# Causal attention block with layer norm and top-2 mixture of experts

A Trainium2 kernel in raw Bass, and a series of changes to it. Each change is traced through the code, then its result is given.

The kernel runs causal attention over 8 batches of four 128-row tiles, normalises the result into `rows`, and sends each row to its two chosen experts. The Vector engine computes two slots for every row; Pool scatters the rows into the DRAM tensor `slots` with indirect DMAs. The expert phase walks 71 slot tiles in bodies of 8: SP loads a tile, PE transposes and multiplies it, Activation applies the nonlinearity, the Vector engine weighs the result into a ring of 16, and Pool scatters it into `returned`. The tile numbers of the first 25 tiles come from a first table, the other 46 from `rest_table` once all batches are routed. Counting semaphores order the five instruction streams, and the last steps add each row's two results, normalise the sum and store the output.

## The inputs

The reference program's inputs, by name, type and shape:

~~~text
L0_attn_embeddings: float32 [8, 512, 128]
L0_attn_W_Q: float32 [128, 128]
L0_attn_W_K: float32 [128, 128]
L0_attn_W_V: float32 [128, 128]
L0_ffn_gate_w: float32 [128, 8]
L0_ffn_gate_b: float32 [8]
L0_ffn_w1: float32 [8, 128, 512]
L0_ffn_b1: float32 [8, 512]
L0_ffn_w2: float32 [8, 512, 128]
L0_ffn_b2: float32 [8, 128]
L0_ffn_ln_g: float32 [128]
L0_ffn_ln_b: float32 [128]
~~~

## The kernel

This version passes the check below. Parts that the changes do not touch are left out, as marked.

~~~python
from contextlib import ExitStack
import concourse.bass as bass
from concourse import mybir
F32 = mybir.dt.float32
F16 = mybir.dt.float16
BF16 = mybir.dt.bfloat16
I32 = mybir.dt.int32
U32 = mybir.dt.uint32
U8 = mybir.dt.uint8
ALU = mybir.AluOpType
ACT = mybir.ActivationFunctionType
AX = mybir.AxisListType
P = 128
FIRST = 4
UNROLL = 8
LAG = 4
W1_LAG = 3
AHEAD = 3
W1_AHEAD = 2
TEMPERATURE = 0.9
EPS = 1e-5
BSCALE = 64.0
MASKED = -1e30
RSQRT_MAGIC = float(0x5F3759DF)
def moe_block(nc, emb, W_Q, W_K, W_V, gate_w, gate_b, w1, b1, w2, b2, ln_g, ln_b, out):
    B, S, D = emb.shape
    E, _, F = w1.shape
    TB = S // P
    NT = B * TB
    N = NT * P
    FC = F // P
    TOPK = 2
    SCALE = float(D) ** -0.5
    assert D == P and TB == 4 and E == 8
    PARTS = (4, 6, 7, 8)
    NP = len(PARTS)
    REGION = N + P
    SLOTS = REGION * E + (E - 1) * P
    J = N * TOPK // P + E - 1
    FULL = FIRST * TB * TOPK - (E - 1)
    WHOLE = [b * TB * TOPK + E - 1 for b in PARTS]
    REST = J - FULL
    BODIES = -(-J // UNROLL)
    LAST = J - (BODIES - 1) * UNROLL
    BOUND = FULL // UNROLL
    PADS_IN = BOUND - 1
    BLOCKS = 2 * E - 1
    ROW = D + 2
    GATE, BACK = D, D + 1
    slots = nc.dram_tensor("slots", [SLOTS, ROW], F32, kind="Internal").ap()
    returned = nc.dram_tensor("returned", [TOPK * N + BLOCKS * P, D], F32, kind="Internal").ap()
    ctx = ExitStack()
    with ctx:
        def sb(name, shape, dt=F32):
            return ctx.enter_context(nc.sbuf_tensor(name, shape, dt))
        def sem(name):
            return ctx.enter_context(nc.semaphore(name))
        ident = sb("ident", [P, P])
        ident_b = sb("ident_b", [P, P], BF16)
        mask = sb("mask", [P, P], BF16)
        before = sb("before", [P, P], F16)
        ones_h = sb("ones_h", [P, P], F16)
        ones = sb("ones", [P, NP * E])
        eps = sb("eps", [P, 1])
        unused = sb("unused", [P, 1])
        expert_id = sb("expert_id", [P, E])
        first_place = sb("first_place", [P, E])
        tile_start = sb("tile_start", [1, REST])
        x = sb("x", [P, NT, D])
        wq, wk, wv = (sb(n, [P, D]) for n in ("wq", "wk", "wv"))
        wqkT = sb("wqkT", [P, 2 * D])
        mqk = sb("mqk", [P, D])
        xT = sb("xT", [P, S])
        gT = sb("gT", [P, S])
        v = sb("v", [P, TB, D])
        OFF = [P * i * (i + 1) // 2 for i in range(TB + 1)]
        probs = sb("probs", [P, OFF[TB]])
        probsT = sb("probsT", [P, OFF[TB]])
        negmax = sb("negmax", [P, NT])
        rowsum = sb("rowsum", [P, NT])
        rinv = sb("rinv", [P, TB])
        z = sb("z", [P, TB, D])
# ... lines 83 to 86 left out
        xnT = sb("xnT", [P, S])
        rows = sb("rows", [P, TOPK, NT, ROW])
        gw = sb("gw", [P, E])
        gb = sb("gb", [P, E])
# ... lines 91 to 94 left out
        topi = sb("topi", [P, TB, E], U32)
        gap = sb("gap", [P, NT])
        egap = sb("egap", [P, NT])
        chosen = sb("chosen", [P, 2, TOPK, TB, E], F16)
        both = sb("both", [P, 2, TB + 1, E], F16)
        running = sb("running", [P, 2, E])
        place = sb("place", [P, TB * E])
        picked_place = sb("picked_place", [P, TOPK, TB * E])
        slot_f = sb("slot_f", [P, TOPK * TB])
        slot_of = sb("slot_of", [P, B, TOPK * TB], U32)
        count = sb("count", [1, E])
        totals = sb("totals", [1, NP * E])
# ... lines 107 to 116 left out
        found = sb("found", [1, REST], I32)
        pad_at = sb("pad_at", [1, E], I32)
        expert_of = sb("expert_of", [1, LAG + J + 2], I32)
        row_of = sb("row_of", [1, J], I32)
# ... lines 121 to 124 left out
        LO = 32
# ... lines 126 to 130 left out
        RING = 4
# ... lines 132 to 137 left out
        Y_RING = 16
        y = x[:, 0:Y_RING, :]
        EARLY = 4 * TB
        pair = sb("pair", [P, TOPK, NT, D])
        sum_stats = sb("sum_stats", [P, NT, 6])
        sum_moments = sb("sum_moments", [P, NT, 2])
        sum_var, sum_tmp = sb("sum_var", [P, NT]), sb("sum_tmp", [P, NT])
        sum_rstd, sum_shift = sb("sum_rstd", [P, NT]), sb("sum_shift", [P, NT])
        bank = [ctx.enter_context(nc.psum_tensor(f"bank{i}", [P, 512], F32)) for i in range(8)]
        A0, A1, S01, S2, S3, T0, T1, O = bank
# ... lines 148 to 150 left out
        def psT(s):
            return ps_of_step[(s - AHEAD) % 4][:, 0:P]
        def psY(s):
            return ps_of_step[(s + LAG) % 4][:, P:P + D]
# ... lines 155 to 166 left out
        v_psum, v_ready = sem("v_psum"), sem("v_ready")
        scores_psum, negmax_ready = sem("scores_psum"), sem("negmax_ready")
        probs_ready = sem("probs_ready")
        pT_psum, pT_ready = sem("pT_psum"), sem("pT_ready")
        attn_psum, attn_read = sem("attn_psum"), sem("attn_read")
        xn_ready, xnT_psum, xnT_ready = sem("xn_ready"), sem("xnT_psum"), sem("xnT_ready")
        rstd_ready, rows_copied = sem("rstd_ready"), [sem(f"rows_copied{b}") for b in range(B)]
        logits_psum, logits_read = sem("logits_psum"), sem("logits_read")
        gap_ready, egap_ready = sem("gap_ready"), sem("egap_ready")
        both_ready = sem("both_ready")
        route_psum, route_read = sem("route_psum"), sem("route_read")
        dispatch_ready, numbers_ready = sem("dispatch_ready"), sem("numbers_ready")
        pads_known = sem("pads_known")
        dispatched = [sem(f"dispatched{g}") for g in range(2)]
        padded_out = sem("padded_out")
        emptied = sem("emptied")
        bias_loaded, bias_ready = sem("bias_loaded"), sem("bias_ready")
        b1_psum, b1_ready = sem("b1_psum"), sem("b1_ready")
        slot_loaded = [sem(f"slot_loaded{s}") for s in range(UNROLL)]
        slot_read = sem("slot_read")
        wait_held = sem("wait_held")
        w1_ready = sem("w1_ready")
        w1_loaded = [sem(f"w1_loaded{s}") for s in range(UNROLL)]
        first_psum, step_done = sem("first_psum"), sem("step_done")
        slotT_ready, h_ready, y_ready = sem("slotT_ready"), sem("h_ready"), sem("y_ready")
# ... lines 192 to 198 left out
        NCONST, FIRST_CONST = 13 + B, 4
        UNITS = 3
        UNIT = [(0, 1), (2,), (3,)]
        block = ctx.enter_context(nc.Block())
        def xn(t):
            return rows[:, 0, t, 0:D]
        def returns_to(end):
            return [16 * len(range(s, end, Y_RING)) for s in range(Y_RING)]
        LOAD_AT = {b: WHOLE[0] + 14 + b for b in range(4)} | {b: WHOLE[1] + 10 + b for b in (4, 5)}
        LN_B_AT = WHOLE[0] - 3
        HEAD_AT, TAIL_AT, UNITS_A_TILE = 49, 59, 2
        NORM_AT = ((0, 57), (1, 69))
        LAST_ACT = TB // 2
        ROOTS = ((4, 6), (6, 7), (4, 5), (5, 6), (7, 8), (7, 8), (6, 7))
        def root_tiles(r):
            return slice(ROOTS[r][0] * TB, ROOTS[r][1] * TB)
        def units(tail):
            return (4 if tail else 3) * EARLY // TB + 3
        @block.sync
        def _(sp):
            emb_t = emb.rearrange("b (t p) d -> b p t d", p=P)
            def load_x(b):
                sp.dma_start(x[:, b * TB:(b + 1) * TB, :], emb_t[b]).then_inc(x_loaded[b], 16)
            def copy_rows(b):
                tiles = slice(b * TB, (b + 1) * TB)
                sp.wait_ge(xn_ready, b + 1)
                sp.dma_start(rows[:, 1, tiles, 0:D], rows[:, 0, tiles, 0:D]).then_inc(rows_copied[b], 16)
            def fill_pads(e, at):
                sp.dma_start(slots[bass.ds(at, P), :], empty[:, e, :]).then_inc(padded_out, 16)
            def pad_rows():
                sp.wait_ge(pads_known, 1)
                _, at = nc.values_load_multi_w_load_instructions(
                    pad_at[0:1, :], engines=[mybir.EngineType.SP], min_val=0, max_val=SLOTS - P,
                    skip_runtime_bounds_check_because="a region has room for a tile behind its last row")
                return at
            def tile_rows(first, n):
                _, at = nc.values_load_multi_w_load_instructions(
                    row_of[0:1, bass.ds(first, n)], engines=[mybir.EngineType.SP], min_val=0, max_val=SLOTS - P,
                    skip_runtime_bounds_check_because="table_link() computes a tile's first row")
                return at
            def tile_experts(first, n):
                _, e = nc.values_load_multi_w_load_instructions(
                    expert_of[0:1, bass.ds(LAG + first, n)], engines=[mybir.EngineType.SP], min_val=0, max_val=E - 1,
                    skip_runtime_bounds_check_because="table_link() computes 0 .. E - 1")
                return e
            def load_w1(j, e):
                sp.wait_ge(step_done, j - UNROLL + 1)
                sp.dma_start(w1_now[:, j % UNROLL, :], w1[bass.ds(e, 1)].rearrange("a p f -> (a p) f")).then_inc(w1_loaded[j % UNROLL], 16)
            def load_slots(s, at):
                sp.dma_start(slot_x[:, s, :], slots[bass.ds(at, P), :]).then_inc(slot_loaded[s], 16)
            def load_pair(b):
                for k in range(TOPK):
                    sp.dma_start(pair[:, k, b * TB:(b + 1) * TB, :],
                                 returned[k * N + b * S:k * N + (b + 1) * S, :].rearrange("(p t) d -> p t d", p=P)).then_inc(pair_loaded[b], 16)
            def wait_whole(n):
                for r, done in enumerate(returns_to(WHOLE[n])):
                    sp.wait_ge(y_returned[r], done)
            load_x(0)
# ... lines 257 to 271 left out
                sp.dma_start(w1_all[:, e, :], w1[e]).then_inc(ew_loaded, 16)
                sp.dma_start(w2_all[:, e * FC * D:(e + 1) * FC * D].rearrange("p (c d) -> p c d", c=FC),
                             w2[e].rearrange("(c p) d -> p c d", p=P)).then_inc(ew_loaded, 16)
            sp.wait_ge(const_ready, NCONST)
            sp.dma_start(slots[REGION * E:SLOTS, :].rearrange("(j p) w -> p j w", p=P), empty[:, E:BLOCKS, :]).then_inc(emptied, 16)
            for b in range(B - 2):
                copy_rows(b)
            sp.wait_ge(numbers_ready, 1)
            first_rows = tile_rows(0, UNROLL)
            sp.wait_ge(dispatched[0], 16 * TOPK * FIRST * TB)
            for s, at in enumerate(first_rows):
                if s == AHEAD + 1:
                    sp.wait_ge(pT_ready, (B - 1) * UNITS + 1)
                elif s == AHEAD + 2:
                    sp.wait_ge(pT_ready, B * UNITS)
                elif s == AHEAD + 3:
                    copy_rows(B - 2)
                load_slots(s, at)
            def body(i):
                tiles = LAST if isinstance(i, int) and i == BODIES - 1 else UNROLL
                at = tile_rows(i * UNROLL, tiles)
                late = isinstance(i, int) and i >= BOUND
                pads = pad_rows() if i == PADS_IN else []
                first_w1 = max(i * UNROLL - W1_LAG, BOUND * UNROLL) if late else 0
                experts = tile_experts(first_w1, i * UNROLL + tiles - W1_LAG - first_w1) if late else []
                for s in range(tiles):
                    j = i * UNROLL + s
                    sp.wait_ge(slot_read, j - (UNROLL - 1))
                    sp.sem_inc(wait_held, 1)
                    if isinstance(i, int) and j == FULL:
                        sp.wait_ge(dispatched[1], 16 * TOPK * (B - FIRST) * TB)
                        sp.wait_ge(padded_out, 16 * E)
                        sp.wait_ge(emptied, 16)
                    load_slots(s, at[s])
                    if i == PADS_IN:
                        fill_pads(s, pads[s])
                    if j == UNROLL + AHEAD - 1:
                        copy_rows(B - 1)
                    if late and j - W1_LAG >= BOUND * UNROLL:
                        load_w1(j - W1_LAG, experts[j - W1_LAG - first_w1])
                    for b, at_j in LOAD_AT.items():
                        if isinstance(i, int) and j == at_j:
                            if b in (0, FIRST):
                                wait_whole(0 if b < FIRST else 1)
                            load_pair(b)
            for i in range(1, BOUND):
                body(i)
            sp.wait_ge(numbers_ready, 2)
            for i in range(BOUND, BODIES):
                body(i)
            for k, e in enumerate(tile_experts(J - W1_LAG, W1_LAG)):
                load_w1(J - W1_LAG + k, e)
            wait_whole(2)
            load_pair(B - 2)
            wait_whole(3)
            load_pair(B - 1)
            out_p = out.rearrange("b (t p) d -> p (b t) d", p=P)
            sp.wait_ge(res_ready, EARLY // 2)
            sp.dma_start(out_p[:, 0:EARLY, :], pair[:, 1, 0:EARLY, :]).then_inc(stored, 16)
            for b, parts in ((4, 1), (5, 1), (7, 1), (6, 2)):
                sp.wait_ge(late_ready[b], parts)
                sp.dma_start(out_p[:, b * TB:(b + 1) * TB, :], pair[:, 1, b * TB:(b + 1) * TB, :]).then_inc(stored, 16)
            sp.wait_ge(stored, 16 * 5)
        @block.tensor
        def _(pe):
            def transpose_x(b):
                pe.wait_ge(x_loaded[b], 16)
                if b:
                    pe.wait_ge(v_ready, b)
                for t in range(TB):
                    m = nc.tensor.transpose(A0[:, t * P:(t + 1) * P], x[:, b * TB + t, :], ident[:])
                m.then_inc(xT_psum, 1)
            def project_g(b):
                pe.wait_ge(xT_ready, b + 1)
                nc.tensor.matmul(A0[:], mqk[:], xT[:], start=True, stop=True).then_inc(g_psum, 1)
            def project_v(b):
                pe.wait_ge(g_ready, b + 1)
                for t in range(TB):
                    m = nc.tensor.matmul(A0[:, t * P:(t + 1) * P], xT[:, t * P:(t + 1) * P], wv[:], start=True, stop=True)
                m.then_inc(v_psum, 1)
            def scores(b):
                pe.wait_ge(g_ready, b + 1)
                if b:
                    pe.wait_ge(probs_ready, b * UNITS)
                for u in range(UNITS):
                    for i in UNIT[u]:
                        nc.tensor.matmul(score[i], gT[:, i * P:(i + 1) * P], xT[:, 0:(i + 1) * P], start=True, stop=False)
                        m = nc.tensor.matmul(score[i][:, i * P:(i + 1) * P], ident_b[:], mask[:], start=False, stop=True)
                    m.then_inc(scores_psum, 1)
            def transpose_probs(b, u):
                bk = (T0, T1, T0)[u]
                pe.wait_ge(probs_ready, b * UNITS + (u + 1))
                if u == 2:
                    pe.wait_ge(pT_ready, b * UNITS + 1)
                elif u == 0 and b:
                    pe.wait_ge(pT_ready, b * UNITS)
                o0 = OFF[UNIT[u][0]]
                for i in UNIT[u]:
# ... lines 370 to 373 left out
            def weigh_values(b, u):
                pe.wait_ge(pT_ready, b * UNITS + (u + 1))
                if u == 0:
                    pe.wait_ge(v_ready, b + 1)
                    if b:
                        pe.wait_ge(attn_read, b)
                for i in UNIT[u]:
                    for j in range(i + 1):
                        o = OFF[i] + j * P
                        m = nc.tensor.matmul(O[:, i * P:(i + 1) * P], probsT[:, o:o + P], v[:, j, :],
                                             start=(j == 0), stop=(j == i))
                if u == UNITS - 1:
                    m.then_inc(attn_psum, 1)
            def transpose_xn(b):
                pe.wait_ge(xn_ready, b + 1)
                if b:
                    pe.wait_ge(logits_read, b)
                    pe.wait_ge(route_read, b)
                else:
                    pe.wait_ge(b1_ready, 1)
                for t in range(TB):
# ... lines 395 to 412 left out
            def transpose_slots(i, s):
                pe.wait_ge(slot_loaded[s], i * 16 + 16)
                if not isinstance(i, int) or i * UNROLL + s - AHEAD >= LAG + 4:
                    pe.wait_ge(y_ready, i * UNROLL + (s - AHEAD - LAG - 3))
                return nc.tensor.transpose(psT(s), slot_x[:, s, 0:D], ident[:])
            def step(b):
# ... lines 419 to 434 left out
                if b == B - 1:
                    pe.wait_ge(v_ready, B)
                    pe.wait_ge(pT_ready, B * UNITS)
                    for s in range(AHEAD):
                        transpose_slots(0, s).then_inc(first_psum, 1)
# ... lines 440 to 465 left out
            def one_hot(e):
                return by_expert[:].bitcast(U8)[:, bass.ds(e[1], 2 * P)].bitcast(F16)
            def expand(i, s, late):
                pe.wait_ge(slotT_ready, i * UNROLL + (s + 1))
                if late:
                    pe.wait_ge(w1_loaded[s], (i - BOUND) * 16 + 16)
                else:
                    pe.wait_ge(w1_ready, i * UNROLL + (s + 1))
# ... lines 474 to 496 left out
            def body(i, first=False, late=False, last=False):
                tiles = LAST if last else UNROLL
                e = expert_numbers(i * UNROLL, tiles)
                for s in range(tiles):
                    if s + AHEAD < tiles:
                        transpose_slots(i, s + AHEAD)
                    elif not last:
                        transpose_slots(i + 1, s + AHEAD - UNROLL)
                    if not first or s >= LAG:
                        contract(i * UNROLL + s - LAG, (s - LAG) % UNROLL, e[s])
                    if not first and s == 3:
                        pe.wait_ge(route_read, B)
                    expand(i, s, late)
                    if first and s == 0:
                        prefix_sums(B - 2)
                    if first and s == 2:
                        transpose_xn(B - 1)
                    if first and s == 3:
                        gate(B - 1)
                    if first and s == 5:
                        prefix_sums(B - 1)
# ... lines 518 to 528 left out
        def _(act):
            def copy_g(b):
                act.wait_ge(g_psum, b + 1)
                nc.scalar.activation(gT[:], A0[:], ACT.Copy).then_inc(g_ready, 1)
            def copy_v(b):
                act.wait_ge(v_psum, b + 1)
                nc.scalar.activation(v[:].rearrange("p t d -> p (t d)"), A0[:], ACT.Copy).then_inc(v_ready, 1)
            def copy_xnT(b):
                act.wait_ge(xnT_psum, b + 1)
                nc.scalar.activation(xnT[:], A1[:], ACT.Copy).then_inc(xnT_ready, 1)
            def copy_probsT(b, u):
                act.wait_ge(pT_psum, b * UNITS + (u + 1))
                a, n = OFF[UNIT[u][0]], OFF[UNIT[u][-1] + 1] - OFF[UNIT[u][0]]
                nc.scalar.activation(probsT[:, a:a + n], (T0, T1, T0)[u][:, 0:n], ACT.Copy).then_inc(pT_ready, 1)
            def normalise_x(b):
                act.wait_ge(rstd_ready, b + 1)
# ... lines 545 to 547 left out
            def exponentials(b):
                for u in range(UNITS):
                    act.wait_ge(negmax_ready, b * UNITS + (u + 1))
                    for i in UNIT[u]:
                        col = slice(b * TB + i, b * TB + i + 1)
# ... lines 553 to 555 left out
            def copy_xT(b):
                act.wait_ge(xT_psum, b + 1)
                nc.scalar.activation(xT[:], A0[:], ACT.Copy).then_inc(xT_ready, 1)
            def gate_tanh(b):
                tiles = slice(b * TB, (b + 1) * TB)
                act.wait_ge(gap_ready, b + 1)
                nc.scalar.activation(egap[:, tiles], gap[:, tiles], ACT.Tanh, scale=0.5 / TEMPERATURE).then_inc(egap_ready, 1)
# ... lines 563 to 599 left out
            def take_w1(s, e):
                nc.scalar.activation(w1_now[:, s % UNROLL, :], w1_all[:, bass.ds(e, 1), :].rearrange("p a f -> p (a f)"),
                                     ACT.Copy).then_inc(w1_ready, 1)
# ... lines 603 to 610 left out
            def scale_and_shift(k):
                return nc.scalar.activation(pair[:, 1, k, :], pair[:, 0, k, :], ACT.Identity,
                                            bias=sum_shift[:, k:k + 1], scale=sum_rstd[:, k:k + 1])
            def normalise(second, first, end):
                act.wait_ge(moments_ready, second + 1)
                for t in range(first, end, 2):
                    scale_and_shift(t)
                    scale_and_shift(t + 1).then_inc(res_ready if second else normed, 1)
            def take_root(r):
                act.wait_ge(aggregated, r + 1)
# ... lines 621 to 628 left out
            def body(i, first=False, last=False):
                tiles = LAST if last else UNROLL
                late = isinstance(i, int) and i >= BOUND
                n = tiles + W1_AHEAD if not isinstance(i, int) or i < BOUND - 1 else tiles
                e = expert_numbers(i * UNROLL + LAG, n)
                for s in range(tiles):
                    if not late and s + W1_AHEAD < n:
                        take_w1(s + W1_AHEAD, e[s + W1_AHEAD])
                    gelu(i * UNROLL + s, s, act.snap(e[s] * FC))
                    if first and s == 0:
                        normalise_x(B - 1)
                    if first and s == 2:
                        copy_xnT(B - 1)
                    if first and s == 4:
                        gate_tanh(B - 1)
                    if isinstance(i, int):
                        for second, at in NORM_AT:
                            t = 2 * (i * UNROLL + s - at)
                            if 0 <= t < EARLY:
                                normalise(second, t, t + 2)
# ... lines 649 to 678 left out
        def _(dve):
            vec = nc.vector
            def maxima(b, u):
                dve.wait_ge(scores_psum, b * UNITS + (u + 1))
                for i in UNIT[u]:
                    m = vec.reduce_max(negmax[:, b * TB + i:b * TB + i + 1], score[i], AX.X, negate=True)
                m.then_inc(negmax_ready, 1)
# ... lines 686 to 710 left out
            def add_ln_b(b):
                x1 = rows[:, 0, b * TB:(b + 1) * TB, 0:D]
                vec.tensor_tensor(x1, x1, lnb[:].rearrange("p (a d) -> p a d", a=1).broadcast_to([P, TB, D]), ALU.add)
            def copy_slots(j, s):
                if isinstance(j, int) and j < AHEAD:
                    dve.wait_ge(first_psum, j + 1)
                else:
                    dve.wait_ge(step_done, j - (AHEAD - 1))
                vec.tensor_copy(slot_back[:, bass.ds(j, 1)], slot_x[:, s % UNROLL, BACK:ROW])
                vec.tensor_copy(slot_gate[:, j % (2 * UNROLL):j % (2 * UNROLL) + 1], slot_x[:, s % UNROLL, GATE:BACK]).then_inc(slot_read, 1)
                vec.tensor_copy(slot_xT[:, s % RING, :], psT(s)).then_inc(slotT_ready, 1)
            def norm_and_choose(b, norm=True, choose=True, route=None, table=False):
# ... lines 723 to 762 left out
                if choose:
                    for k in range(TOPK):
                        vec.tensor_tensor(chosen[:, buf, k, :, :],
                                          expert_id[:].rearrange("p (a e) -> p a e", a=1).broadcast_to([P, TB, E]),
# ... lines 767 to 785 left out
            ROUTE_LINKS = 4
            def route_link(b, q):
                tiles, buf = slice(b * TB, (b + 1) * TB), b % 2
                so_far = running[:, buf, :] if b else first_place[:]
                if q == 0:
                    dve.wait_ge(route_psum, b + 1)
                    vec.tensor_tensor(place[:].rearrange("p (t e) -> p t e", e=E),
                                      prefix_psum[:, 0:TB * E].rearrange("p (t e) -> p t e", e=E),
                                      so_far.rearrange("p (a e) -> p a e", a=1).broadcast_to([P, TB, E]), ALU.add)
                    vec.tensor_tensor(running[:, 1 - buf, :], prefix_psum[:, TB * E:], so_far, ALU.add).then_inc(route_read, 1)
                elif q == 1:
                    if b + 1 in PARTS:
                        k = PARTS.index(b + 1)
                        vec.tensor_copy(totals[:, k * E:(k + 1) * E], running[0:1, 1 - buf, :])
                    vec.tensor_tensor(picked_place[:], place[:].rearrange("p (a m) -> p a m", a=1).broadcast_to([P, TOPK, TB * E]),
                                      chosen[:, buf, :, :, :].rearrange("p k t e -> p k (t e)"), ALU.mult)
                elif q == 2:
                    vec.tensor_reduce(slot_f[:], picked_place[:].rearrange("p k (t e) -> p (k t) e", e=E), AX.X, ALU.add)
                    dve.wait_ge(egap_ready, b + 1)
                    vec.tensor_scalar(rows[:, 0, tiles, GATE], egap[:, tiles], -0.5, 0.5, ALU.mult, ALU.add)
                else:
                    vec.tensor_copy(slot_of[:, b, :], slot_f[:])
                    vec.tensor_scalar(rows[:, 1, tiles, GATE], egap[:, tiles], 0.5, 0.5, ALU.mult, ALU.add).then_inc(dispatch_ready, 1)
            ONE_EXPERT = 65536.0
            def tiles_by(n, m):
                return tile_start[:, 0:n].rearrange("p (t a) -> p t a", a=1).broadcast_to([1, n, m])
            def by_tiles(row, n, m):
                return row.rearrange("p (a e) -> p a e", a=1).broadcast_to([1, n, m])
            def split_found(first, n):
                vec.tensor_scalar(row_of[:, first:first + n], found[:, 0:n], 0xFFFF, None, ALU.bitwise_and)
                vec.tensor_scalar(expert_of[:, LAG + first:LAG + first + n], found[:, 0:n], 16, None,
                                  ALU.logical_shift_right).then_inc(numbers_ready, 1)
            def first_table(q):
# ... lines 819 to 831 left out
                elif q == 5:
                    vec.tensor_tensor(some, some, by_tiles(skip[:, 0:E], FULL, E), ALU.mult)
                    vec.tensor_scalar(taken[:], taken[:], float(FULL * P), 0.0, ALU.add, ALU.max)
                elif q == 6:
                    vec.tensor_reduce(steps[:, 0:FULL], some, AX.X, ALU.add)
                    vec.tensor_tensor(taken[:], taken[:], full[:], ALU.min)
                elif q == 7:
                    vec.tensor_tensor(found[:, 0:FULL], steps[:, 0:FULL], tile_start[:, 0:FULL], ALU.add)
                else:
                    split_found(0, FULL)
            def rest_table(q):
                if q == 0:
                    vec.tensor_copy(pad_at[:], running[0:1, B % 2, :]).then_inc(pads_known, 1)
                    vec.tensor_tensor(up[:].rearrange("p (k e) -> p k e", e=E), totals[:].rearrange("p (k e) -> p k e", e=E),
                                      by_tiles(first_place[0:1, :], NP, E), ALU.subtract)
                elif q == 1:
                    vec.tensor_scalar(up_i[:], up[:], float(P - 1), None, ALU.add)
                elif q == 2:
                    vec.tensor_scalar(up_i[:], up_i[:], -P, None, ALU.bitwise_and)
                elif q == 3:
                    vec.tensor_copy(up[:], up_i[:])
                elif q == 4:
                    vec.tensor_tensor(part_rows[:, 0:E], up[:, 0:E], taken[:], ALU.subtract)
                    vec.tensor_tensor(part_rows[:, E:], up[:, E:], up[:, 0:(NP - 1) * E], ALU.subtract)
                    vec.tensor_tensor(part_at[:, 0:E], first_place[0:1, :], taken[:], ALU.add)
                    vec.tensor_tensor(part_at[:, E:NP * E].rearrange("p (k e) -> p k e", e=E),
                                      up[:, 0:(NP - 1) * E].rearrange("p (k e) -> p k e", e=E),
                                      by_tiles(first_place[0:1, :], NP - 1, E), ALU.add)
                elif q == 5:
                    vec.tensor_tensor_scan(ends[:], ones[0:1, :], part_rows[:], 0.0, ALU.mult, ALU.add)
                    vec.tensor_tensor(skip[:], part_at[:, 1:NP * E + 1], part_at[:, 0:NP * E], ALU.subtract)
                elif q == 6:
                    vec.tensor_tensor(passed[:], tiles_by(REST, NP * E), by_tiles(ends[:], REST, NP * E), ALU.is_ge)
                    vec.tensor_tensor(skip[:], skip[:], part_rows[:], ALU.subtract)
                elif q == 7:
                    vec.tensor_tensor(skip[:], skip[:], expert_up[:].rearrange("p k e -> p (k e)"), ALU.add)
                elif q == 8:
                    vec.tensor_tensor(passed[:], passed[:], by_tiles(skip[:], REST, NP * E), ALU.mult)
                elif q == 9:
                    vec.tensor_reduce(steps[:], passed[:], AX.X, ALU.add)
                elif q == 10:
                    vec.scalar_tensor_tensor(out=found[:], in0=steps[:], scalar=part_at[:, 0:1], in1=tile_start[:],
                                             op0=ALU.add, op1=ALU.add)
                else:
                    split_found(FULL, REST)
            def step(b):
                for u in range(UNITS):
                    if b < B - 1:
                        maxima(b + 1, u)
# ... lines 881 to 883 left out
                if b > 2:
                    dve.drain()
                    route_link(b - 2, UNITS)
                residual(b)
                if b == 1:
                    norm_and_choose(1, norm=False)
                if b == B - 1:
                    for s in range(AHEAD):
                        copy_slots(s, s)
                norm_and_choose(b, choose=b > 1, route=0 if b == 1 else None, table=b - 2 == FIRST - 1)
            def split_biases():
                dve.wait_ge(bias_loaded, 32)
# ... lines 896 to 908 left out
            dve.wait_ge(ones_ready, 1)
            for u in range(UNITS):
                maxima(0, u)
            dve.wait_ge(const_ready, NCONST)
# ... lines 913 to 926 left out
            def over(row, n):
                return row[:].rearrange("p (a d) -> p a d", a=1).broadcast_to([P, n, D])
            def minus_mean_times_rstd(tiles):
                return vec.scalar_tensor_tensor(out=sum_shift[:, tiles].rearrange(one, a=1), in0=sum_moments[:, tiles, 0:1],
                                                scalar=-1.0, in1=sum_rstd[:, tiles].rearrange(one, a=1),
                                                op0=ALU.mult, op1=ALU.mult)
# ... lines 933 to 943 left out
            def add_pair(b):
                tiles = slice(b * TB, (b + 1) * TB)
                dve.wait_ge(pair_loaded[b], 16 * TOPK)
                vec.tensor_tensor(pair[:, 0, tiles, :], pair[:, 0, tiles, :], pair[:, 1, tiles, :], ALU.add)
            def take_stats(b):
                for t in range(b * TB, (b + 1) * TB):
                    vec.bn_stats(sum_stats[:, t, :], pair[:, 0, t, :])
            def aggregate(b):
                for t in range(b * TB, (b + 1) * TB):
                    m = vec.bn_aggr(sum_moments[:, t, :], sum_stats[:, t, :])
                return m
            def times_g(b):
                z_ = pair[:, 1, b * TB:(b + 1) * TB, :]
                vec.tensor_tensor(z_, z_, over(lng, TB), ALU.mult)
            def plus_x(b):
                tiles = slice(b * TB, (b + 1) * TB)
                vec.tensor_tensor(pair[:, 0, tiles, :], pair[:, 1, tiles, :], rows[:, 0, tiles, 0:D], ALU.add)
# ... lines 961 to 977 left out
            HEAD_UNITS = units(0)
            def final_units(first, end):
                done = 0
                for tail in (0, 1):
# ... lines 982 to 984 left out
                    done += units(tail)
                for q, (what, b) in enumerate(((add_pair, 4), (take_stats, 4), (aggregate, 4), (add_pair, 5), (take_stats, 5))):
                    if first <= done + q < end:
                        dve.drain()
# ... lines 989 to 997 left out
            def centre_times_g(b):
                for t in range(b * TB, (b + 1) * TB):
                    vec.scalar_tensor_tensor(out=pair[:, 1, t, :], in0=pair[:, 0, t, :], scalar=sum_moments[:, t, 0:1],
                                             in1=lng[:], op0=ALU.subtract, op1=ALU.mult)
            def times_rstd_plus_x(b):
                for t in range(b * TB, (b + 1) * TB):
                    vec.scalar_tensor_tensor(out=pair[:, 0, t, :], in0=pair[:, 1, t, :], scalar=sum_rstd[:, t:t + 1],
                                             in1=rows[:, 0, t, 0:D], op0=ALU.mult, op1=ALU.add)
# ... lines 1006 to 1053 left out
            def body(i, first=False, last=False):
                for s in range(LAST if last else UNROLL):
                    if not last or s + AHEAD < LAST:
                        copy_slots(i * UNROLL + s + AHEAD, s + AHEAD)
                    if s >= LAG:
                        weigh(i, s - LAG)
                    elif not first:
                        weigh(i - 1, s - LAG + UNROLL)
                    if first and s == 3:
                        norm_and_choose(B, norm=False)
                    if first and s in (6, 7):
                        for q in (2 * s - 12, 2 * s - 11):
                            dve.drain()
                            route_link(B - 1, q)
                    if isinstance(i, int) and i == 1:
                        for q in ((0, 1, 2, 3), (4, 5), (6, 7), (8,), (9,), (10, 11), (), ())[s]:
                            dve.drain()
                            rest_table(q)
                    j = i * UNROLL + s
                    if j == LN_B_AT:
                        dve.wait_ge(small_loaded, 32)
                        dve.wait_ge(dispatched[0], 16 * TOPK * FIRST * TB)
                        dve.wait_ge(dispatched[1], 16 * TOPK * (B - FIRST) * TB)
                    if LN_B_AT <= j < LN_B_AT + B:
                        add_ln_b(j - LN_B_AT)
                    if isinstance(i, int):
                        if HEAD_AT <= j < TAIL_AT:
                            u = (j - HEAD_AT) * UNITS_A_TILE
                            final_units(u, min(u + UNITS_A_TILE, HEAD_UNITS))
                        elif j >= TAIL_AT:
                            u = HEAD_UNITS + (j - TAIL_AT) * UNITS_A_TILE
                            final_units(u, u + UNITS_A_TILE)
            for q in range(ROUTE_LINKS):
                dve.drain()
                route_link(B - 2, q)
            body(0, first=True)
            for i in range(1, BODIES):
                body(i, last=(i == BODIES - 1))
            for j in range(J - LAG, J):
                weigh(j // UNROLL, j % UNROLL)
            last_steps()
        @block.gpsimd
        def _(pool):
            made = sem("made")
            g_ = nc.gpsimd
            g_.memset(ident[:], 0.0).then_inc(made, 1)
            g_.memset(mask[:], 0.0).then_inc(made, 1)
            pool.wait_ge(made, 2)
            g_.affine_select(out=ident[:], in_=ident[:], compare_op=ALU.not_equal, fill=1.0, base=0,
                             pattern=[[-1, P]], channel_multiplier=1).then_inc(const_ready, 1)
            g_.affine_select(out=mask[:], in_=mask[:], compare_op=ALU.is_ge, fill=MASKED, base=0,
                             pattern=[[-1, P]], channel_multiplier=1).then_inc(const_ready, 1)
            g_.memset(before[:], 1.0).then_inc(const_ready, 1)
            pool.wait_ge(const_ready, 3)
            g_.tensor_copy(ident_b[:], ident[:]).then_inc(const_ready, 1)
            g_.affine_select(out=before[:], in_=before[:], compare_op=ALU.is_gt, fill=0.0, base=0,
                             pattern=[[1, P]], channel_multiplier=-1).then_inc(const_ready, 1)
            g_.memset(ones_h[:], 1.0).then_inc(const_ready, 1)
            small = dict(channel_multiplier=0, allow_small_or_imprecise_dtypes=True)
            g_.iota(expert_id[:], [[1, E]], base=0, **small).then_inc(const_ready, 1)
            g_.iota(tile_start[:], [[P, REST]], base=0, **small).then_inc(const_ready, 1)
            g_.iota(first_place[:], [[REGION, E]], base=0, **small).then_inc(const_ready, 1)
            for b in range(B):
                g_.iota(rows[:, :, b * TB:(b + 1) * TB, BACK], [[N, TOPK], [1, TB]], base=b * S, channel_multiplier=TB,
                        allow_small_or_imprecise_dtypes=True).then_inc(const_ready, 1)
            g_.memset(expert_of[:], 0).then_inc(const_ready, 1)
            g_.memset(bias[:], 0.0).then_inc(const_ready, 1)
            g_.memset(empty[:], 0.0).then_inc(made, 1)
            g_.memset(by_expert[:], 0.0).then_inc(made, 1)
            pool.wait_ge(made, 4)
            g_.iota(empty[:, :, BACK], [[P, BLOCKS]], base=TOPK * N, channel_multiplier=1,
                    allow_small_or_imprecise_dtypes=True).then_inc(const_ready, 1)
            hot = by_expert[:].rearrange("p (e m) -> p e m", e=E)
            g_.affine_select(out=hot, in_=hot, compare_op=ALU.not_equal, fill=1.0 / BSCALE, base=0,
                             pattern=[[-1, E], [0, P]], channel_multiplier=1).then_inc(made, 1)
            pool.wait_ge(made, 5)
            g_.affine_select(out=hot, in_=hot, compare_op=ALU.not_equal, fill=1.0 / BSCALE, base=-LO,
                             pattern=[[-1, E], [0, P]], channel_multiplier=1).then_inc(const_ready, 1)
            RETURNS_AHEAD = 3
            def dispatch(b, t):
                for k in range(TOPK):
                    c = k * TB + t
                    g_.indirect_dma_start(slots, bass.IndirectOffsetOnAxis(ap=slot_of[:, b, c:c + 1], axis=0),
                                          rows[:, k, b * TB + t, :], None).then_inc(dispatched[0 if b < FIRST else 1], 16)
            def give_back(j):
                pool.wait_ge(y_ready, j + 1)
                g_.indirect_dma_start(returned, bass.IndirectOffsetOnAxis(ap=slot_back[:, j:j + 1], axis=0),
                                      y[:, j % Y_RING, :], None).then_inc(y_returned[j % Y_RING], 16)
            for b in range(B):
                if b == B - 1:
                    for j in range(RETURNS_AHEAD):
                        give_back(j)
                pool.wait_ge(dispatch_ready, b + 1)
                pool.wait_ge(rows_copied[b], 16)
                for t in range(TB):
                    dispatch(b, t)
            for j in range(RETURNS_AHEAD, J):
                give_back(j)
_INS = ["L0_attn_embeddings", "L0_attn_W_Q", "L0_attn_W_K", "L0_attn_W_V", "L0_ffn_gate_w", "L0_ffn_gate_b",
        "L0_ffn_w1", "L0_ffn_b1", "L0_ffn_w2", "L0_ffn_b2", "L0_ffn_ln_g", "L0_ffn_ln_b"]
def kernel(**inputs):
# ... lines 1155 to 1160 left out
    for name in _INS:
        a = _np.ascontiguousarray(inputs[name])
        arrays[f"in_{name}_dram"] = a
        args.append(nc.dram_tensor(f"in_{name}_dram", a.shape, _mybir.dt.from_np(a.dtype), kind="ExternalInput").ap())
    shape = arrays["in_L0_attn_embeddings_dram"].shape
    args.append(nc.dram_tensor("out_0_dram", shape, _mybir.dt.float32, kind="ExternalOutput").ap())
# ... lines 1167 to 1170 left out
~~~

## The check

Each version is built for the chip and then run in the instruction-level simulator with its race detector on. The run must end, and the outputs must be finite and agree with the reference within bounds. A version can fail by a data race (a PSUM bank conflict among them), a semaphore race, a deadlock, NaN or inf, wrong values, a read of memory that it has not written, or a refusal by the build. The simulator fills memory that was never written with NaN and refuses most reads of bytes that still belong to an earlier tile.

## Change 1, to the kernel above

~~~diff
--- before.py
+++ after.py
@@ -17,6 +17,7 @@
 W1_LAG = 3
 AHEAD = 3
 W1_AHEAD = 2
+PAUSE = 200
 TEMPERATURE = 0.9
 EPS = 1e-5
 BSCALE = 64.0
@@ -43,7 +44,6 @@
     BODIES = -(-J // UNROLL)
     LAST = J - (BODIES - 1) * UNROLL
     BOUND = FULL // UNROLL
-    PADS_IN = BOUND - 1
     BLOCKS = 2 * E - 1
     ROW = D + 2
     GATE, BACK = D, D + 1
@@ -63,6 +63,7 @@
         ones = sb("ones", [P, NP * E])
         eps = sb("eps", [P, 1])
         unused = sb("unused", [P, 1])
+        pause_out = sb("pause_out", [1, PAUSE])
         expert_id = sb("expert_id", [P, E])
         first_place = sb("first_place", [P, E])
         tile_start = sb("tile_start", [1, REST])
@@ -176,7 +177,6 @@
         both_ready = sem("both_ready")
         route_psum, route_read = sem("route_psum"), sem("route_read")
         dispatch_ready, numbers_ready = sem("dispatch_ready"), sem("numbers_ready")
-        pads_known = sem("pads_known")
         dispatched = [sem(f"dispatched{g}") for g in range(2)]
         padded_out = sem("padded_out")
         emptied = sem("emptied")
@@ -226,7 +226,6 @@
             def fill_pads(e, at):
                 sp.dma_start(slots[bass.ds(at, P), :], empty[:, e, :]).then_inc(padded_out, 16)
             def pad_rows():
-                sp.wait_ge(pads_known, 1)
                 _, at = nc.values_load_multi_w_load_instructions(
                     pad_at[0:1, :], engines=[mybir.EngineType.SP], min_val=0, max_val=SLOTS - P,
                     skip_runtime_bounds_check_because="a region has room for a tile behind its last row")
@@ -281,17 +280,13 @@
             sp.wait_ge(dispatched[0], 16 * TOPK * FIRST * TB)
             for s, at in enumerate(first_rows):
                 if s == AHEAD + 1:
-                    sp.wait_ge(pT_ready, (B - 1) * UNITS + 1)
-                elif s == AHEAD + 2:
-                    sp.wait_ge(pT_ready, B * UNITS)
-                elif s == AHEAD + 3:
                     copy_rows(B - 2)
                 load_slots(s, at)
+            copy_rows(B - 1)
             def body(i):
                 tiles = LAST if isinstance(i, int) and i == BODIES - 1 else UNROLL
                 at = tile_rows(i * UNROLL, tiles)
                 late = isinstance(i, int) and i >= BOUND
-                pads = pad_rows() if i == PADS_IN else []
                 first_w1 = max(i * UNROLL - W1_LAG, BOUND * UNROLL) if late else 0
                 experts = tile_experts(first_w1, i * UNROLL + tiles - W1_LAG - first_w1) if late else []
                 for s in range(tiles):
@@ -303,10 +298,6 @@
                         sp.wait_ge(padded_out, 16 * E)
                         sp.wait_ge(emptied, 16)
                     load_slots(s, at[s])
-                    if i == PADS_IN:
-                        fill_pads(s, pads[s])
-                    if j == UNROLL + AHEAD - 1:
-                        copy_rows(B - 1)
                     if late and j - W1_LAG >= BOUND * UNROLL:
                         load_w1(j - W1_LAG, experts[j - W1_LAG - first_w1])
                     for b, at_j in LOAD_AT.items():
@@ -317,6 +308,8 @@
             for i in range(1, BOUND):
                 body(i)
             sp.wait_ge(numbers_ready, 2)
+            for e, at in enumerate(pad_rows()):
+                fill_pads(e, at)
             for i in range(BOUND, BODIES):
                 body(i)
             for k, e in enumerate(tile_experts(J - W1_LAG, W1_LAG)):
@@ -841,7 +834,7 @@
                     split_found(0, FULL)
             def rest_table(q):
                 if q == 0:
-                    vec.tensor_copy(pad_at[:], running[0:1, B % 2, :]).then_inc(pads_known, 1)
+                    vec.tensor_copy(pad_at[:], running[0:1, B % 2, :])
                     vec.tensor_tensor(up[:].rearrange("p (k e) -> p k e", e=E), totals[:].rearrange("p (k e) -> p k e", e=E),
                                       by_tiles(first_place[0:1, :], NP, E), ALU.subtract)
                 elif q == 1:
@@ -1066,7 +1059,7 @@
                             dve.drain()
                             route_link(B - 1, q)
                     if isinstance(i, int) and i == 1:
-                        for q in ((0, 1, 2, 3), (4, 5), (6, 7), (8,), (9,), (10, 11), (), ())[s]:
+                        for q in ((0, 1), (2, 3), (4, 5), (6, 7), (8,), (9,), (10,), (11,))[s]:
                             dve.drain()
                             rest_table(q)
                     j = i * UNROLL + s
@@ -1095,6 +1088,7 @@
         @block.gpsimd
         def _(pool):
             made = sem("made")
+            paused = sem("paused")
             g_ = nc.gpsimd
             g_.memset(ident[:], 0.0).then_inc(made, 1)
             g_.memset(mask[:], 0.0).then_inc(made, 1)
@@ -1130,12 +1124,18 @@
             g_.affine_select(out=hot, in_=hot, compare_op=ALU.not_equal, fill=1.0 / BSCALE, base=-LO,
                              pattern=[[-1, E], [0, P]], channel_multiplier=1).then_inc(const_ready, 1)
             RETURNS_AHEAD = 3
+            def pause(n):
+                g_.memset(pause_out[:], 0.0).then_inc(paused, 1)
+                pool.wait_ge(paused, n)
             def dispatch(b, t):
                 for k in range(TOPK):
+                    pause((b * TB + t) * TOPK + k + 1 + (RETURNS_AHEAD if b == B - 1 else 0))
                     c = k * TB + t
                     g_.indirect_dma_start(slots, bass.IndirectOffsetOnAxis(ap=slot_of[:, b, c:c + 1], axis=0),
                                           rows[:, k, b * TB + t, :], None).then_inc(dispatched[0 if b < FIRST else 1], 16)
             def give_back(j):
+                if j < J - 4:
+                    pause(NT * TOPK + j + 1 if j >= RETURNS_AHEAD else NT * TOPK - TB * TOPK + j + 1)
                 pool.wait_ge(y_ready, j + 1)
                 g_.indirect_dma_start(returned, bass.IndirectOffsetOnAxis(ap=slot_back[:, j:j + 1], axis=0),
                                       y[:, j % Y_RING, :], None).then_inc(y_returned[j % Y_RING], 16)
~~~

The change drops pads_known and SP's pT_ready waits, issues the fill_pads and copy_rows(B - 1) transfers at other points, spreads rest_table over eight tiles, and puts a counted memset before most indirect DMAs. Two things are to be checked: whether the numbers_ready wait orders pad_rows()'s read of pad_at behind its write, and whether every pause(n) waits for exactly the memsets issued so far.

`vec.tensor_copy(pad_at[:], running[0:1, B % 2, :])` is the first line of step 0 of rest_table, run at tile 0 of the Vector engine's body(1). A `dve.drain()` precedes every later step, and step 11, `split_found(FULL, REST)`, raises numbers_ready to 2. The Trainium skill's PSUM page calls the Vector queue a strict FIFO and says that a drain waits for an idle engine, so a count of 2 means pad_at is written. SP calls pad_rows() behind `sp.wait_ge(numbers_ready, 2)`. Tile 18, the highest that body(1) copies, is loaded in front of that wait. The eight fills bring padded_out to 128 before body(3) asks for it. copy_rows(B - 1) still has its own wait for xn_ready at 8.

Each pause adds 1 to paused, on Pool alone. Batches 0 to 6 dispatch 56 times and ask for 1 to 56. The first three give_back calls ask for 64 - 8 + j + 1, which is 57 to 59. Batch 7, shifted by 3, asks for 60 to 67. Tiles 3 to 66 ask for 64 + j + 1, which is 68 to 131. Each n equals the memsets issued so far, so every wait is met.

Verdict: it passes the check.

Result: the version passed the check.

## Change 2, on top of change 1

~~~diff
--- before.py
+++ after.py
@@ -1124,18 +1124,12 @@
             g_.affine_select(out=hot, in_=hot, compare_op=ALU.not_equal, fill=1.0 / BSCALE, base=-LO,
                              pattern=[[-1, E], [0, P]], channel_multiplier=1).then_inc(const_ready, 1)
             RETURNS_AHEAD = 3
-            def pause(n):
-                g_.memset(pause_out[:], 0.0).then_inc(paused, 1)
-                pool.wait_ge(paused, n)
             def dispatch(b, t):
                 for k in range(TOPK):
-                    pause((b * TB + t) * TOPK + k + 1 + (RETURNS_AHEAD if b == B - 1 else 0))
                     c = k * TB + t
                     g_.indirect_dma_start(slots, bass.IndirectOffsetOnAxis(ap=slot_of[:, b, c:c + 1], axis=0),
                                           rows[:, k, b * TB + t, :], None).then_inc(dispatched[0 if b < FIRST else 1], 16)
             def give_back(j):
-                if j < J - 4:
-                    pause(NT * TOPK + j + 1 if j >= RETURNS_AHEAD else NT * TOPK - TB * TOPK + j + 1)
                 pool.wait_ge(y_ready, j + 1)
                 g_.indirect_dma_start(returned, bass.IndirectOffsetOnAxis(ap=slot_back[:, j:j + 1], axis=0),
                                       y[:, j % Y_RING, :], None).then_inc(y_returned[j % Y_RING], 16)
~~~

The change removes pause() and its calls from dispatch and give_back, so the indirect DMAs are issued without a memset and a wait on paused between them. Two things are to be checked: whether dispatch_ready and rows_copied alone order dispatch's reads of slot_of and rows behind their writes, and whether y_ready alone does so for give_back's reads of y and slot_back.

dispatch(b, t) reads a column of slot_of and all 130 columns of `rows[:, k, b * TB + t, :]`. route_link writes the gate column of half 0 at `q == 2`; its last link writes slot_of and then half 1's gate column, whose instruction raises dispatch_ready. Columns 0:D of half 1 come from copy_rows(b), which first waits for xn_ready at b + 1, the signal for half 0. By the Trainium skill's DMA page the full 16 in rows_copied[b] means that the data has landed. The BACK columns are iotas counted in const_ready, and SP waits for NCONST = 21 before its first copy_rows. The two Pool waits cover every byte read.

give_back(j) waits for y_ready at j + 1, the count of finished tiles of y. In the bodies, copy_slots writes slot_back for tile j at position j - 3 of the Vector stream and weigh takes that tile at j + 4, seven positions behind. The removed memset wrote only pause_out, and only Pool waited on paused, so it carried no order from another engine.

Verdict: it passes the check.

Result: the version passed the check.

## Change 3, to the kernel above

~~~diff
--- before.py
+++ after.py
@@ -303,10 +303,6 @@
                         sp.wait_ge(padded_out, 16 * E)
                         sp.wait_ge(emptied, 16)
                     load_slots(s, at[s])
-                    if i == PADS_IN:
-                        fill_pads(s, pads[s])
-                    if j == UNROLL + AHEAD - 1:
-                        copy_rows(B - 1)
                     if late and j - W1_LAG >= BOUND * UNROLL:
                         load_w1(j - W1_LAG, experts[j - W1_LAG - first_w1])
                     for b, at_j in LOAD_AT.items():
@@ -317,6 +313,8 @@
             for i in range(1, BOUND):
                 body(i)
             sp.wait_ge(numbers_ready, 2)
+            for e, at in enumerate(pad_rows()):
+                fill_pads(e, at)
             for i in range(BOUND, BODIES):
                 body(i)
             for k, e in enumerate(tile_experts(J - W1_LAG, W1_LAG)):
~~~

The change takes the fill_pads calls and the copy_rows(B - 1) call out of the sync body, and issues the fill_pads calls after the second numbers_ready wait. Two things are to be checked: whether all E fill_pads transfers are issued before SP waits on padded_out, and whether rows_copied[B - 1] reaches the 16 that the gpsimd stream waits for.

The new loop calls pad_rows() once and then fill_pads for e = 0 to 7, each adding 16 to padded_out, 128 in all. It stands in front of `for i in range(BOUND, BODIES)`, and the wait for 16 * E = 128 comes in body(3) at `j == FULL`, tile 25. All eight transfers are issued before that wait, so this place holds.

The remaining copy_rows calls are `for b in range(B - 2)`, batches 0 to 5, and `copy_rows(B - 2)`, batch 6. Batch 7's call left with the diff, so rows_copied[7] stays 0. In its last batch Pool gives back tiles 0 to 2 and stops at `pool.wait_ge(rows_copied[b], 16)`, in front of eight dispatches.

dispatched[1] therefore holds batches 4 to 6 only, 3 * 8 * 16 = 384. SP at tile 25 waits for 16 * 2 * 4 * 4 = 512 and stops before that load. slot_loaded[1] stays at 48, while PE's transpose_slots(3, 1) needs 64. Pool waits for a copy absent from SP's stream, SP waits for Pool, and PE waits for SP.

Verdict: it deadlocks.

Result: the version deadlocked.

~~~text
DeadlockException: Deadlock detected!
simulate(): machine quiescent with 8 timeline(s) still parked — deadlock:
  The program has branches, so an instruction said to be still to come may never run.
  Core 0: PL is stuck at I-7424 (RegisterMove, just before kernel.py:1134): rows_copied7 (Sem143) is 0 and must be >= 16. Nothing found on this core adds to it.
  Core 0: DVE is stuck at I-6532 (TensorCopy, kernel.py:717): step_done (Sem182) is 22 and must be >= 23. PE I-2116 (Matmult, kernel.py:478) adds 1 on each pass of its loop, and PE is stuck in that loop at I-2303; 26 more instructions would add to it.
[cut]
~~~

## Change 4, to the kernel above

~~~diff
--- before.py
+++ after.py
@@ -1066,7 +1066,7 @@
                             dve.drain()
                             route_link(B - 1, q)
                     if isinstance(i, int) and i == 1:
-                        for q in ((0, 1, 2, 3), (4, 5), (6, 7), (8,), (9,), (10, 11), (), ())[s]:
+                        for q in ((0, 1), (2, 3), (4, 5), (6, 7), (8,), (9,), (10,), (11,))[s]:
                             dve.drain()
                             rest_table(q)
                     j = i * UNROLL + s
@@ -1095,6 +1095,7 @@
         @block.gpsimd
         def _(pool):
             made = sem("made")
+            paused = sem("paused")
             g_ = nc.gpsimd
             g_.memset(ident[:], 0.0).then_inc(made, 1)
             g_.memset(mask[:], 0.0).then_inc(made, 1)
~~~

The change spreads the twelve rest_table steps over all eight tiles of the Vector engine's body(1), and creates a semaphore paused that nothing uses. Two things are to be checked: whether each rest_table step runs behind a drain after the steps whose results it reads, and whether numbers_ready reaches 2 without the Vector engine depending on an engine that waits for it.

The tuple lists steps 0 to 11 once each in ascending order over s = 0 to 7, and `dve.drain()` stands in front of every `rest_table(q)`. Step 0 writes up, steps 1 to 3 round it through up_i, and step 4 makes part_rows and part_at. Step 5 turns these into ends and skip, steps 6 and 7 make passed and correct skip, step 8 multiplies the two, step 9 sums into steps, step 10 writes found and step 11 splits it. Each step after step 0 reads what a lower q wrote, with a drain between. copy_slots and weigh run in between: copy_slots writes slot_back, slot_gate and slot_xT only, and weigh fills the ring y.

Step 11 raises numbers_ready to 2 at `s == 7`, behind copy_slots for tile 18. SP loads tiles 16 to 23 in body(2), ahead of `sp.wait_ge(numbers_ready, 2)`. It enters body(2) on pads_known, raised at `s == 0`. Its last load there, j = 23, needs slot_read 16, which the copy of tile 15 gives at `s == 4`. Rows 8 to 23 come from `split_found(0, FULL)`, 25 entries. No printed wait leads back to the second count.

Verdict: it passes the check.

Result: the version passed the check.
